# A change to a kernel

A Trainium2 kernel in raw Bass for eight cores. Each change is traced through the code before it is run; then its result is given, and at the end why.

## The inputs

From the reference program:

~~~python
kernel_name = 'mk_adaln_ffn_d4_seqx_r8_904e47'
~~~

The reference program's inputs, by name, type and shape, before any split over the cores:

~~~text
x: float32 [128, 32, 512]
cond_128: float32 [128, 128]
fside_S_0: float32 [32]
L0_cond_W0: float32 [128, 128]
L0_cond_b0: float32 [128]
L0_cond_W1: float32 [128, 128]
L0_cond_b1: float32 [128]
L0_cond_W2: float32 [128, 8]
L0_cond_b2: float32 [8]
L0_cond_weight: float32 [8, 32, 32, 1]
L0_cond_bias_k: float32 [8, 32]
L0_ffn_W: float32 [512, 512]
L0_ffn_bias: float32 [512]
L0_ffn_A: float32 [16, 16, 512]
L0_ffn_Bf: float32 [16, 512, 16]
L0_ffn_coeffs: float32 [16]
L0_ffn_scales: float32 [16]
L1_cond_weight: float32 [32, 8, 9]
L1_cond_c_weight: float32 [32, 128]
L1_ffn_router_w: float32 [4, 512]
L1_ffn_A: float32 [4, 16, 512]
L1_ffn_B: float32 [4, 512, 16]
L2_cond_W0: float32 [128, 128]
L2_cond_b0: float32 [128]
L2_cond_W1: float32 [128, 128]
L2_cond_b1: float32 [128]
L2_cond_W2: float32 [128, 8]
L2_cond_b2: float32 [8]
L2_cond_weight: float32 [8, 32, 32, 1]
L2_cond_bias_k: float32 [8, 32]
L2_ffn_weight: float32 [512, 512]
L2_ffn_bias: float32 [512]
L2_ffn_lora_A: float32 [3, 16, 512]
L2_ffn_lora_B: float32 [3, 512, 16]
L2_ffn_lora_start_indices: int32 [4]
L3_cond_weight: float32 [32, 8, 9]
L3_cond_c_weight: float32 [32, 128]
L3_ffn_inter_w: float32 [512, 2048]
L3_ffn_inter_b: float32 [2048]
L3_ffn_output_w: float32 [2048, 512]
L3_ffn_output_b: float32 [512]
~~~

## The kernel

This version passes the check below. Parts that the changes do not touch are left out, as marked.

~~~python
from contextlib import ExitStack
import numpy as np
import concourse.bass as bass
from concourse import mybir
F32 = mybir.dt.float32
F32R = mybir.dt.float32r
I32 = mybir.dt.int32
ALU = mybir.AluOpType
ACT = mybir.ActivationFunctionType
AXX = mybir.AxisListType.X
CORES = 8
P = 128
B_ALL, C, D = 128, 32, 512
B = B_ALL // CORES
ROWS = B * C
NB = P // C
T = B // NB
S = D // P
HALVES = 2
HR = ROWS // HALVES
HT = T // HALVES
# ... lines 22 to 26 left out
SHIFTS = 3
MK = 8
COND = 128
E0, R = 16, 16
ER = E0 * R // P
# ... lines 32 to 34 left out
R2 = E2 * R
# ... lines 36 to 41 left out
W0, W2 = 0, 1
PIECES = 2 + 2 * GROUPS
RAW_SLOTS, SPLIT_SLOTS, HID_SLOTS = 2, 4, 3
# ... lines 45 to 48 left out
def columns(*fields):
    at, n = {}, 0
    for name, width in fields:
        at[name] = slice(n, n + width)
        n += width
    return at, n
FIRST, FIRST_W = columns(
# ... lines 56 to 72 stand in the diff
    def __init__(self, eng, sem):
        self.eng, self.sem, self.n = eng, sem, 0
    def __call__(self, instruction):
        self.n += 1
        instruction.then_inc(self.sem, 1)
        self.eng.wait_ge(self.sem, self.n)
def program(nc, a, out):
    with ExitStack() as ctx:
        def sb(name, shape, dt=F32):
            return ctx.enter_context(nc.sbuf_tensor(name, shape, dt))
        def sem(name):
            return ctx.enter_context(nc.semaphore(name))
        def hi_lo(name, shape):
            return {part: sb(f"{name}_{part}", shape, F32R) for part in ("hi", "lo")}
        psum = ctx.enter_context(nc.psum_tensor("psum", [P, 8, 512], F32))
        first = sb("first_pack", [P, FIRST_W])
        mixp = sb("mix_pack", [P, MIXP_W])
        later = sb("later_pack", [P, LATER_W])
        lora = sb("lora_pack", [P, LORA_W])
        bands = sb("bands", [P, BANDS_W])
        ids = sb("ids", [R2, IDS_W], I32)
        merge = sb("merge_pack", [P, MERGE_W])
# ... lines 95 to 98 left out
        ones_r = sb("ones", [P, P], F32R)
# ... lines 100 to 103 left out
        att_tiles = sb("att_in_tile", [B, T, 2, MK])
        att = sb("att", [P, T, 2, MK])
# ... lines 106 to 113 left out
        mix = {n: sb(f"mix{n}", [P, T, P]) for n in (0, 2)}
        spread2 = sb("aggb_spread2", [R2, ROWS])
        ctxb = sb("context_bias", [P, 2, B])
        rows_all = sb("rows", [P, T * WIDE2])
        rows = rows_all[:, 0:T * D].rearrange("p (t d) -> p t d", t=T)
        z = rows_all[:].rearrange("p (t d) -> p t d", t=T)
        res = sb("residual", [P, B, S, C])
        act2 = hi_lo("turned", [P, S * ROWS])
        win = hi_lo("windows", [P, B, P + 2])
        raw = sb("piece_raw", [P, RAW_SLOTS, S, D])
        piece_all = {part: [sb(f"piece_{part}{n}", [P, S * (WIDE2 if n == W2 else D)], F32R)
# ... lines 125 to 133 stand in the diff
        gt = sb("above", [P, T, E1, E1])
        rank_of = sb("rank_of", [P, T, E1])
        top, den = sb("top_logit", [P, T]), sb("gate_sum", [P, T])
        gate = sb("gate", [P, T, E1])
# ... lines 138 to 144 stand in the diff
        count = sb("starts_passed", [R2, B])
# ... lines 146 to 154 stand in the diff
        att_placed, conv_turned = sem("att_placed"), sem("conv_turned")
        spread_done, z0_done, mixed0 = sem("spread_done"), sem("z0_done"), sem("mixed0")
        turned, convolved = sem("turned"), sem("convolved")
# ... lines 158 to 173 stand in the diff
        conv_based, gate_shifted, gated_done = sem("conv_based"), sem("gate_shifted"), sem("gated_done")
        att_ready, bias_split = sem("att_ready"), sem("bias_split")
# ... lines 176 to 183 stand in the diff
        rank_out = [merge[:, MERGE[f"Bf{e}"]] for e in range(ER)]
        scale = merge[:, MERGE["coef"]]
        condT = first[:, FIRST["condT"]]
        small_bands = bands[:], {k: v[:].rearrange("p n d f -> p (n d f)") for k, v in band.items()}
        small_loras = lora[:], {k: v[:] for k, v in low2.items()}
        small_a2 = (later[:, LATER["A2"]].rearrange("p (s f) -> p s f", s=S), {k: v[:, :, D:] for k, v in w2.items()})
        BANDS, A2S, LORAS = 1, 2, 3
        def bank_pair(h):
            return psum[:, 4 + 2 * h:6 + 2 * h, :].rearrange("p k (s r) -> p (k s) r", s=S // 2)
# ... lines 193 to 206 left out
        def midT_ps(h):
            return psum[0:R2, (7, 0)[h], 0:HR]
        def res_half(h):
            return res[:, h * HB:(h + 1) * HB].rearrange("p b s c -> p s b c")
        def input_part(v, k, h):
            return v[:].rearrange("p (s b c) -> p s b c", s=S, c=C)[:, 2 * k:2 * k + 2, h * HB:(h + 1) * HB]
        def by_batch(v):
            return v.rearrange("p (b c) -> p b c", c=C)
        def piece_part(part, n, q):
            return w2[part][:, q, 0:D] if n == W2 else piece[part][n % SPLIT_SLOTS][:, q]
        def half(h):
            return slice(h * HR, (h + 1) * HR)
        def tile(q):
            return slice(q * P, (q + 1) * P)
# ... lines 221 to 238 left out
        def _(sp):
            def load(name, dst):
                sp.dma_start(dst, a[name]).then_inc(loaded[name], 16)
# ... lines 242 to 244 left out
            def load_first(part):
                sp.dma_start(first[:, FIRST_PARTS[part]], a["first"][:, FIRST_PARTS[part]])\
                    .then_inc(loaded[part], 16)
            def load_merge(name):
                part = MERGE_PARTS[name]
                sp.dma_start(merge[:, part], a["merge"][:, part]).then_inc(loaded[name], 16)
            def load_x(h):
# ... lines 252 to 277 stand in the diff
            load_piece(down_piece(0))
            for n in range(4, PIECES):
                sp.wait_ge(piece_split, n - 2)
                load_piece(n)
            for s in range(S - 1):
                sp.wait_ge(out_done, s + 1)
                sp.dma_start(out[:, s], rows[:, s]).then_inc(out_stored, 16)
            for h in range(HALVES):
                sp.wait_ge(out_done, S + h)
                sp.dma_start(out[:, S - 1, half(h)], rows[:, S - 1, half(h)]).then_inc(out_stored, 16)
            sp.wait_ge(out_stored, 16 * (S + 1))
        @block.gpsimd
        def _(pool):
            link = Links(pool, pool_chain)
            nc.gpsimd.memset(ones, 1.0).then_inc(filled, 1)
            for part in ("hi", "lo"):
                for end in (0, P + 1):
# ... lines 295 to 306 stand in the diff
                    .then_inc(small_split, 1)
            def piece_low(n):
                for q in range(S):
                    pool.wait_ge(piece_hi, S * (n - 1) + q + 1)
                    part = {k: piece_part(k, n, q) for k in piece}
                    last = nc.gpsimd.tensor_tensor(part["lo"], raw[:, n % RAW_SLOTS, q], part["hi"].bitcast(F32),
# ... lines 313 to 319 stand in the diff
            pool.wait_ge(agg2_ready, 1)
            mixing_matrix(nc.gpsimd, 2)
            pool.wait_ge(bias_split, 1)
            bias_diagonal(nc.gpsimd, "hi").then_inc(diag_hi, 1)
            bias_diagonal(nc.gpsimd, "lo").then_inc(diag_lo, 1)
# ... lines 325 to 328 left out
            nc_sum(a2_sum[:], a2_sum[:], a2[:, 3], ALU.add).then_inc(a2_summed, 1)
            pool.wait_ge(x2_lo, 2 * HALVES)
# ... lines 331 to 333 left out
        def _(pe):
            def product(dst, lhsT, rhs, start=True, stop=True):
                return nc.tensor.matmul(dst, lhsT, rhs, start=start, stop=stop)
            TERMS = (("hi", "hi"), ("lo", "hi"), ("hi", "lo"))
            def turned_in(v, h):
                return {k: x[:].rearrange("p (s r) -> p s r", s=S)[:, :, half(h)] for k, x in v.items()}
# ... lines 340 to 343 left out
            def do_attention():
                pe.wait_ge(h_gelu, 2)
                for s, layer in enumerate((0, 2)):
                    last = product(psum[0:B, 2, s * MK:(s + 1) * MK], h1[:, s, :], first[:, FIRST[f"W2_{layer}"]])
                last.then_inc(att_done, 1)
# ... lines 349 to 414 stand in the diff
                    last = nc.tensor.transpose(win_ps(b // NB)[:, b % NB, :], res[:, b].rearrange("p s c -> p (s c)"),
                                               ident)
                    if b % NB == NB - 1:
                        last.then_inc(turned, 1)
            def do_conv(layer, q, terms=(0, 1, 2)):
                for n in terms:
                    i, j = TERMS[n]
                    pe.wait_ge(win_lo if j == "lo" else win_hi, T * layer + q + 1)
# ... lines 423 to 425 left out
                if 2 in terms:
                    last.then_inc(convolved, 1)
            def do_back(layer, q):
                pe.wait_ge(conv_based, T * layer + q + 1)
                for b in range(NB):
# ... lines 431 to 462 stand in the diff
            do_back(0, 0)
            do_conv(0, 2, (0, 1))
            do_back(0, 1)
            do_conv(0, 2, (2,))
            def do_feat(h):
                pe.wait_ge(conv_kept, HT * (h + 1))
# ... lines 469 to 531 left out
            pe.wait_ge(small_split, A2S)
# ... lines 533 to 535 left out
            pe.wait_ge(feat_kept, HALVES)
            do_z(1, (0,))
            do_delta(1)
# ... lines 539 to 555 stand in the diff
            do_adapters(1)
            do_conv(1, 0)
            do_turn(1, x3_done)
# ... lines 559 to 605 left out
                do_down(FK - 1, s).then_inc(summed, 1)
        @block.scalar
# ... lines 608 to 618 stand in the diff
                                                bias=first[:, FIRST[f"b{n}_{layer}"]])
                last.then_inc(h_gelu, 1)
# ... lines 621 to 652 stand in the diff
            act.wait_ge(bias_split, 1)
            for part, ready in (("hi", diag_hi), ("lo", diag_lo)):
                for t in range(T):
# ... lines 656 to 668 stand in the diff
                    act.wait_ge(down_done if n % 2 else up_done, FG * ((n - SPLIT_SLOTS - 2) // 2 + 1))
                for q in range(S):
                    nc.scalar.copy(piece_part("hi", n, q), raw[:, n % RAW_SLOTS, q]).then_inc(piece_hi, 1)
            def keep_conv(q):
                act.wait_ge(conv_turned, q + 1)
# ... lines 674 to 683 stand in the diff
                keep_win(0, q)
            small_high("lora", *small_loras)
# ... lines 686 to 709 left out
            def keep_z(t):
                act.wait_ge(z_done, t + 1)
                nc.scalar.copy(z[:, t, :].rearrange("p (i f) -> p i f", i=2), z_ps(t)).then_inc(z_kept, 1)
            def split_midT(h):
                act.wait_ge(midT_masked, h + 1)
                nc.scalar.copy(midS[0:R2, half(h)], midT[:, half(h)]).then_inc(midT_hi, 1)
            act.wait_ge(filled, 6)
# ... lines 717 to 719 left out
            split_x2(1)
# ... lines 721 to 727 stand in the diff
            piece_high(up_piece(0))
# ... lines 729 to 731 left out
            def conv3_high(q):
                act.wait_ge(conv_turned, T + q + 1)
                nc.scalar.copy(act2["hi"][:].rearrange("p (j r) -> p j r", j=S)[:, :, tile(q)]
                               .rearrange("p j (b o) -> p b j o", o=C), back_ps(q)).then_inc(conv3_hi, 1)
# ... lines 736 to 740 left out
            for f in range(FK):
# ... lines 742 to 744 left out
                nc.scalar.activation(hidden[:, f % 2], up_ps(f), ACT.Gelu_apprx_tanh,
                                     bias=later[:, LATER["interb"]][:, f:f + 1]).then_inc(gelu, 1)
# ... lines 747 to 749 left out
                nc.scalar.copy(hid["hi"][:, f % HID_SLOTS], hidden[:, f % 2]).then_inc(hid_hi, 1)
# ... lines 751 to 753 left out
        def _(dve):
# ... lines 755 to 773 stand in the diff
                    .unsqueeze(1).to_broadcast([P, T, 2, MK]), att[:], ALU.mult))
                link(nc.vector.tensor_reduce(aggb[:], bk_prod[:], AXX, ALU.add))
                link(nc.vector.tensor_copy(aggb_part["hi"][:], aggb[:]))
# ... lines 777 to 798 stand in the diff
                first[0:B, FIRST["b2"]].rearrange("p (n k) -> p n k", n=2), ALU.add))
# ... lines 800 to 807 stand in the diff
            link(nc.vector.tensor_tensor(att16[:], att16[:], att_sum[:].unsqueeze(2).to_broadcast([B, 2, MK]),
                                         ALU.mult))
            nc.vector.tensor_tensor(
# ... lines 811 to 835 stand in the diff
            for n in range(4):
                start = idf[:, IDS["starts"]][:, n:n + 1]
# ... lines 838 to 857 stand in the diff
                nc.vector.tensor_tensor(win["lo"][:, quad(q), 1:P + 1], win_ps(q),
                                        win["hi"][:, quad(q), 1:P + 1].bitcast(F32), ALU.subtract)\
                    .then_inc(win_lo, 1)
            def add_context(layer, q):
# ... lines 862 to 864 left out
                nc.vector.tensor_tensor(conv_pre[:, q % 2], conv_ps(q),
# ... lines 866 to 878 stand in the diff
            add_context(0, 0)
            dve.wait_ge(prod2_ready, 1)
            nc.vector.tensor_reduce(agg[:], prod, AXX, ALU.add).then_inc(agg2_ready, 1)
# ... lines 882 to 914 left out
            def x2(h):
# ... lines 916 to 919 left out
                for k in range(2):
# ... lines 921 to 923 left out
                    nc.vector.tensor_tensor(part["lo"], res_half(h)[:, 2 * k:2 * k + 2], part["hi"].bitcast(F32),
                                            ALU.subtract).then_inc(x2_lo, 1)
# ... lines 926 to 931 left out
            x2(1)
# ... lines 933 to 939 stand in the diff
                                        chosen[:, h * HB:(h + 1) * HB].unsqueeze(2).to_broadcast([R2, HB, C]),
                                        ALU.mult).then_inc(midT_masked, 1)
            def split_mid(h):
                dve.wait_ge(midT_hi, h + 1)
                nc.vector.tensor_tensor(midS[P // 2:P // 2 + R2, half(h)], midT[:, half(h)],
                                        midS[0:R2, half(h)].bitcast(F32), ALU.subtract).then_inc(midT_lo, 1)
            def x3(h):
                for s in range(S):
# ... lines 948 to 965 stand in the diff
            x3(1)
# ... lines 967 to 974 left out
                nc.vector.tensor_tensor(part["lo"], back_ps(q), part["hi"].bitcast(F32), ALU.subtract)\
# ... lines 976 to 984 left out
                nc.vector.tensor_tensor(hid["lo"][:, slot], hidden[:, f % 2], hid["hi"][:, slot].bitcast(F32),
                                        ALU.subtract).then_inc(hid_lo, 1)
# ... lines 987 to 998 left out
def shared_inputs(i):
# ... lines 1000 to 1004 left out
        for layer in (0, 2):
            f[f"b{n}_{layer}"] = i[f"L{layer}_cond_b{n}"].reshape(P, 1)
    f["b2"] = np.tile(np.concatenate([i["L0_cond_b2"], i["L2_cond_b2"]]), (P, 1))
    part = np.arange(P)
    f["cw1"], f["cw3"] = (np.tile(i[f"L{n}_cond_c_weight"].T, (1, S)) for n in (1, 3))
    f["fside"] = np.tile(i["fside_S_0"], S).reshape(P, 1)
# ... lines 1011 to 1026 left out
    later = {"bias0": i["L0_ffn_bias"].reshape(P, S), "bias2": i["L2_ffn_bias"].reshape(P, S),
# ... lines 1028 to 1035 left out
    bands = np.zeros((S, C, 2, SHIFTS, S, C), np.float32)
    for n, layer in enumerate((1, 3)):
# ... lines 1038 to 1050 left out
    pieces = [turned_weight(i["L0_ffn_W"]), turned_weight(i["L2_ffn_weight"])]
    for n in range(GROUPS):
        pieces += [up[n], down[n]]
    def pack(fields, at, rows=P):
# ... lines 1055 to 1058 left out
def core_inputs(i, shared, core):
    own = slice(core * B, (core + 1) * B)
    x = by_position(i["x"][own])
    f, at = shared["first"]
    fields = dict(f, condT=i["cond_128"][own].T)
    ids = np.concatenate([shared["starts"], np.arange(core * B, (core + 1) * B, dtype=np.int32)])
# ... lines 1065 to 1070 stand in the diff
    from concourse.bacc import Bacc
    from concourse.bass_utils import run_bass_kernel_spmd
    i = {n: np.asarray(v) for n, v in inputs.items()}
    shared = shared_inputs(i)
    maps = [{f"in_{n}": v for n, v in core_inputs(i, shared, core).items()} for core in range(CORES)]
# ... lines 1076 to 1080 left out
    got = run_bass_kernel_spmd(nc, maps, core_ids=list(range(CORES)))
    turned = [got.results[core]["out"].reshape(P, S, B, C) for core in range(CORES)]
    return np.concatenate([y.transpose(2, 3, 0, 1).reshape(B, C, D) for y in turned])
~~~

## The check

Each version is built for the chip and then run in the instruction-level simulator with its race detector on. The run must end, and the outputs must be finite and agree with the reference within bounds. A version can fail by a data race, a semaphore race, a deadlock, NaN or inf, wrong values, a read of memory that it has not written, or a refusal by the build. The simulator fills memory that was never written with NaN and refuses most reads of bytes that still belong to an earlier tile.

## Change 1, to the kernel above

~~~diff
--- before.py
+++ after.py
@@ -56,17 +56,17 @@
     ("condT", B), ("W0_0", P), ("W0_2", P), ("b0_0", 1), ("b0_2", 1), ("W1_0", P), ("W1_2", P), ("b1_0", 1),
     ("b1_2", 1), ("W2_0", MK), ("W2_2", MK), ("b2", 2 * MK), ("in_tile", T), ("place", P), ("cw1", P), ("cw3", P),
     ("fside", 1))
-FIRST_PARTS = {"first": slice(0, FIRST["W1_0"].start), "second": slice(FIRST["W1_0"].start, FIRST["cw1"].start),
-               "third": slice(FIRST["cw1"].start, FIRST_W)}
-MIXP, MIXP_W = columns(("mask", NB), ("bk0", MK), ("bk2", MK), ("wk0", C * MK), ("wk2", C * MK), ("ident", P),
+FIRST_PARTS = {"first": slice(0, FIRST["cw1"].start), "third": slice(FIRST["cw1"].start, FIRST_W)}
+MIXP, MIXP_W = columns(("mask", NB), ("bk0", MK), ("bk2", MK), ("wk0", C * MK), ("ident", P), ("wk2", C * MK),
                        ("adapter", 1), ("lower", E1 * E1))
+MIXP_PARTS = {"mix_a": slice(0, MIXP["wk2"].start), "mix_b": slice(MIXP["wk2"].start, MIXP_W)}
 MERGE, MERGE_W = columns(("coef", ER), ("scal", ER), ("Bf0", D), ("A0", D), ("Bf1", D), ("A1", D))
 MERGE_PARTS = {"merge0": slice(0, MERGE["A0"].stop), "merge1": slice(MERGE["Bf1"].start, MERGE_W)}
 LATER, LATER_W = columns(("bias0", S), ("bias2", S), ("outb", S), ("interb", FK), ("A1", S * NF1), ("A2", S * R2))
 LORA, LORA_W = columns(("B1", D), ("B2", D))
 BANDS_W = 2 * SHIFTS * P
 WIDE2 = D + R2
-WARM = 11
+WARM = 10
 SUM_W = 16
 IDS, IDS_W = columns(("starts", 4), ("batch", B))
 class Links:
@@ -125,9 +125,6 @@
                             for n in range(SPLIT_SLOTS)] for part in ("hi", "lo")}
         piece = {part: [t[:, 0:PIECE].rearrange("p (s f) -> p s f", s=S) for t in tiles]
                  for part, tiles in piece_all.items()}
-        low_rank = {part: {"A": tiles[-1][:, 0:ER * D].rearrange("p (e d) -> p e d", e=ER),
-                           "Bf": tiles[-1][:, ER * D:2 * ER * D].rearrange("p (e d) -> p e d", e=ER)}
-                    for part, tiles in piece_all.items()}
         w2 = {part: tiles[W2][:].rearrange("p (s f) -> p s f", s=S) for part, tiles in piece_all.items()}
         feat = sb("features", [P, T, NF1])
         ge = sb("not_below", [P, T, E1, E1])
@@ -138,7 +135,7 @@
         gated = sb("gated", [P, T, E1, R])
         gatedT = sb("gatedT", [P, ROWS], F32R)
         w_sum, a2_sum = sb("chunks_summed", [P, D]), sb("a2_summed", [P, R2])
-        sums = {n: sb(f"weight_sums{n}", [P, S + 1]) for n in (0, 2)}
+        sums = sb("weight_sums", [P, S + 1])
         midT = conv_pre[0:R2, 1].rearrange("p b m -> p (b m)")
         midS = sb("midT_split", [P, ROWS], F32R)
         idf = sb("ids_float", [R2, IDS_W])
@@ -146,9 +143,9 @@
         chosen = sb("adapter_chosen", [R2, B])
         hid = {part: sb(f"hidden_{part}", [P, HID_SLOTS, ROWS], F32R) for part in ("hi", "lo")}
         diag = {n: {part: t[:, n // 2] for part, t in hid.items()} for n in (0, 2)}
-        loaded = {n: sem(f"{n}_loaded") for n in ("first", "second", "third", "mixp", "merge0", "merge1",
+        loaded = {n: sem(f"{n}_loaded") for n in ("first", "third", "mix_a", "mix_b", "merge0", "merge1", "xr",
                                                   "x0", "x1", "later", "lora", "bands", "ids")}
-        w0_loaded = [sem(f"w0_loaded{q}") for q in range(S)]
+        w0_loaded = [sem(f"w0_loaded{n}") for n in range(2)]
         piece_loaded = [sem(f"piece_loaded{n}") for n in range(RAW_SLOTS)]
         out_stored = sem("out_stored")
         h_done, ctx_done, att_done, merged = sem("h_done"), sem("ctx_done"), sem("att_done"), sem("merged")
@@ -158,16 +155,16 @@
         feat_done, sums_done, gated_turned = sem("feat_done"), sem("sums_done"), sem("gated_turned")
         delta, z_done, mid_mixed = sem("delta"), sem("z_done"), sem("mid_mixed")
         mixed2, up_done, down_done, summed = sem("mixed2"), sem("up_done"), sem("down_done"), sem("out_summed")
-        a_hi, h_gelu, att_exp, spread_kept = sem("a_hi"), sem("h_gelu"), sem("att_exp"), sem("spread_kept")
+        h_gelu, att_exp, spread_kept = sem("h_gelu"), sem("att_exp"), sem("spread_kept")
         agg2_ready, prod2_ready, bias_added = sem("agg2_ready"), sem("prod2_ready"), sem("bias_added")
         w2_summed, a2_summed = sem("w2_summed"), sem("a2_summed")
-        w0_hi, x_hi, z0_kept, win_hi = sem("w0_hi"), sem("x_hi"), sem("z0_kept"), sem("win_hi")
+        w0_hi, x_hi, win_hi = sem("w0_hi"), sem("x_hi"), sem("win_hi")
         gate_exp, gatedT_hi, sums_kept = sem("gate_exp"), sem("gatedT_hi"), sem("sums_kept")
         x2_hi, z_kept, midT_hi = sem("x2_hi"), sem("z_kept"), sem("midT_hi")
         conv_kept, feat_kept, conv3_hi = sem("conv_kept"), sem("feat_kept"), sem("conv3_hi")
         gelu, hid_hi = sem("gelu"), sem("hid_hi")
         piece_hi, small_hi = sem("piece_hi"), sem("small_hi")
-        bf_hi, bf_lo, x_lo = sem("bf_hi"), sem("bf_lo"), sem("x_lo")
+        bf_scaled, x_lo = sem("bf_scaled"), sem("x_lo")
         ctx_kept, att_kept, att_shifted = sem("ctx_kept"), sem("att_kept"), sem("att_shifted")
         mix_ready, diag_hi, diag_lo = sem("mix_ready"), sem("bias_diagonal_hi"), sem("bias_diagonal_lo")
         w0_added, x1_done, win_lo = sem("w0_added"), sem("x1_done"), sem("win_lo")
@@ -176,8 +173,8 @@
         gatedT_lo, x2_done, x2_lo = sem("gatedT_lo"), sem("x2_done"), sem("x2_lo")
         midT_masked, midT_lo, x3_done = sem("midT_masked"), sem("midT_lo"), sem("x3_done")
         conv3_lo, hid_lo, out_done, chain = sem("conv3_lo"), sem("hid_lo"), sem("out_done"), sem("vector_chain")
-        filled, a_lo, w0_lo = sem("filled"), sem("a_lo"), sem("w0_lo")
-        small_split, w_summed, pool_chain = sem("small_split"), sem("w_summed"), sem("gpsimd_chain")
+        filled, w0_lo = sem("filled"), sem("w0_lo")
+        small_split, pool_chain = sem("small_split"), sem("gpsimd_chain")
         piece_split = sem("piece_split")
         ident = mixp[:, MIXP["ident"]]
         rank_in = [merge[:, MERGE[f"A{e}"]] for e in range(ER)]
@@ -252,26 +249,29 @@
                 x = a["xT"][:, h * S * HR:(h + 1) * S * HR]
                 sp.dma_start(res[:, h * HB:(h + 1) * HB].rearrange("p b s c -> p (b s c)"), x)\
                     .then_inc(loaded[f"x{h}"], 16)
-            def load_w0(q):
-                sp.dma_start(raw[:, W0, q], a["pieces"][W0][:, q * D:(q + 1) * D]).then_inc(w0_loaded[q], 16)
+            def load_mix(name):
+                part = MIXP_PARTS[name]
+                sp.dma_start(mixp[:, part], a["mixp"][:, part]).then_inc(loaded[name], 16)
+            def load_w0(n):
+                sp.dma_start(raw[:, W0, 2 * n:2 * n + 2].rearrange("p s f -> p (s f)"),
+                             a["pieces"][W0][:, 2 * n * D:2 * (n + 1) * D]).then_inc(w0_loaded[n], 16)
+            load_first("first")
             load_merge("merge0")
-            load_first("first")
-            load_first("second")
             load_merge("merge1")
-            load_x(0)
-            load_w0(0)
-            load_x(1)
-            for q in range(1, S):
-                load_w0(q)
-            load("mixp", mixp[:])
+            load_mix("mix_a")
+            load("xr", rows_all[:, 0:T * D])
+            for n in range(2):
+                load_w0(n)
+            for h in range(HALVES):
+                load_x(h)
+            load("bands", bands[:])
             load_first("third")
-            load("ids", ids[:])
             load("later", later[:])
-            load("bands", bands[:])
+            load_mix("mix_b")
             load_piece(W2)
             load("lora", lora[:])
+            load("ids", ids[:])
             sp.wait_ge(w0_lo, S)
-            sp.wait_ge(w_summed, 1)
             load_piece(up_piece(0))
             sp.wait_ge(piece_split, W2)
             sp.wait_ge(w2_summed, 1)
@@ -295,12 +295,6 @@
                     nc.gpsimd.memset(win[part][:, :, end:end + 1].bitcast(F32), 0.0).then_inc(filled, 1)
             nc.gpsimd.memset(midS[:].bitcast(F32), 0.0).then_inc(filled, 1)
             nc_sum = nc.gpsimd.tensor_tensor
-            pool.wait_ge(w0_added, 2)
-            link(nc_sum(w_sum[:], raw[:, W0, 0], raw[:, W0, 1], ALU.add))
-            pool.wait_ge(w0_added, 3)
-            link(nc_sum(w_sum[:], w_sum[:], raw[:, W0, 2], ALU.add))
-            pool.wait_ge(w0_added, 4)
-            nc_sum(w_sum[:], w_sum[:], raw[:, W0, 3], ALU.add).then_inc(w_summed, 1)
             def small_low(n, src, parts):
                 pool.wait_ge(small_hi, n)
                 nc.gpsimd.tensor_tensor(parts["lo"], src, parts["hi"].bitcast(F32), ALU.subtract)\
@@ -313,7 +307,9 @@
                                                    ALU.subtract)
                 last.then_inc(piece_split, 1)
             pool.wait_ge(mix_ready, 1)
+            pool.wait_ge(w0_lo, S)
             small_low(BANDS, *small_bands)
+            pool.wait_ge(loaded["mix_b"], 16)
             mixing_products(nc.gpsimd, 1, 2).then_inc(prod2_ready, 1)
             piece_low(W2)
             small_low(A2S, *small_a2)
@@ -349,66 +345,56 @@
             def keep_warm(n):
                 for _ in range(n):
                     product(psum[:, 7, 0:P], ones, ones)
-            def merge_term(e, n):
-                u, v = TERMS[n]
-                pe.wait_ge(a_lo if u == "lo" else a_hi, e + 1)
-                pe.wait_ge(bf_lo if v == "lo" else bf_hi, e + 1)
+            def merge_rank(e):
+                pe.wait_ge(bf_scaled, e + 1)
                 for q in range(S):
-                    last = product(psum[:, 4 + q, :], low_rank[u]["A"][:, e, q * P:(q + 1) * P],
-                                   low_rank[v]["Bf"][:, e, :], e == 0 and n == 0, e == ER - 1 and n == 2)
-                    if e == ER - 1 and n == 2:
+                    last = product(psum[:, 4 + q, :], rank_in[e][:, tile(q)], rank_out[e], e == 0, e == ER - 1)
+                    if e == ER - 1:
                         last.then_inc(merged, 1)
-            def spread_bias(layer, bank):
+            def spread_bias(layer, bank, alone):
                 pe.wait_ge(diag_hi, layer // 2 + 1)
                 product(psum[:, bank, :], ones_r[:], diag[layer]["hi"], True, False)
                 pe.wait_ge(diag_lo, layer // 2 + 1)
-                product(psum[:, bank, :], ones_r[:], diag[layer]["lo"], False, True)\
-                    .then_inc(spread_done, 1)
-            def do_sums(layer, bank):
-                if layer == 2:
-                    pe.wait_ge(w2_summed, 1)
-                    pe.wait_ge(a2_summed, 1)
-                else:
-                    pe.wait_ge(w_summed, 1)
-                for s in range(S + layer // 2):
+                return product(psum[:, bank, :], ones_r[:], diag[layer]["lo"], False, alone)
+            def do_sums(bank):
+                pe.wait_ge(w2_summed, 1)
+                pe.wait_ge(a2_summed, 1)
+                for s in range(S + 1):
                     w = w_sum[:, s * P:(s + 1) * P] if s < S else a2_sum[:]
                     last = product(psum[0:w.shape[1], bank, s * SUM_W:(s + 1) * SUM_W], w, ones[:, 0:SUM_W])
                 last.then_inc(sums_done, 1)
             pe.wait_ge(filled, 1)
             keep_warm(WARM)
-            for n in range(3):
-                merge_term(0, n)
             pe.wait_ge(loaded["first"], 16)
             hidden_layer(0, lambda s: condT)
-            merge_term(1, 0)
-            pe.wait_ge(loaded["second"], 16)
+            keep_warm(2)
             pe.wait_ge(h_gelu, 1)
             hidden_layer(1, lambda s: h0[:, s, :])
-            merge_term(1, 1)
+            keep_warm(2)
             do_attention()
-            merge_term(1, 2)
-            def do_z0(k, tiles):
-                for terms in ((0, 2), (1,)):
-                    for t in tiles:
-                        x = turned_in(act2, t // HT)
-                        for n in terms:
-                            i, j = TERMS[n]
-                            pe.wait_ge(w0_lo if i == "lo" else w0_hi, k + 1)
-                            pe.wait_ge(x_lo if j == "lo" else x_hi, 2 * (t // HT) + k // 2 + 1)
-                            last = product(psum[:, t, :], x[j][:, k, t % HT * P:(t % HT + 1) * P],
-                                           piece[i][W0][:, k], k == 0 and n == 0, k == S - 1 and n == 1)
-                        if k == S - 1 and n == 1:
-                            last.then_inc(z0_done, 1)
-            def do_mix0(h):
-                pe.wait_ge(z0_kept, HT * (h + 1))
-                if h:
-                    pe.wait_ge(bias_added, HALVES)
+            pe.wait_ge(loaded["merge0"], 16)
+            merge_rank(0)
+            pe.wait_ge(att_ready, 1)
+            product(psum[:, 3, 0:T * 2 * MK], first[0:B, FIRST["place"]],
+                    att_tiles[:].rearrange("p t n k -> p (t n k)")).then_inc(att_placed, 1)
+            pe.wait_ge(loaded["merge1"], 16)
+            merge_rank(1)
+            def do_mix0(s):
+                for t in range(T):
+                    last = product(psum[:, s, tile(t)], rows[:, t, tile(s)], mix[0][:, t, :], False, t == T - 1)
+                last.then_inc(mixed0, 1)
+            def do_z0(h, k, n):
+                i, j = TERMS[n]
+                pe.wait_ge(w0_lo if i == "lo" else w0_hi, k + 1)
+                pe.wait_ge(x_lo if j == "lo" else x_hi, k + 1)
                 for s in range(S):
-                    for t in range(HT):
-                        last = product(bank_pair(h)[:, s, t * P:(t + 1) * P],
-                                       rows[:, HT * h + t, s * P:(s + 1) * P], mix[0][:, HT * h + t, :])
-                    if s % 2:
-                        last.then_inc(mixed0, 1)
+                    if k == 0 and n == 0 and s % 2 == 0:
+                        pe.wait_ge(w0_added, 2 * h + s // 2 + 1)
+                    last = product(bank_pair(h)[:, s, :], piece[i][W0][:, k, tile(s)],
+                                   act2[j][:, k * ROWS + h * HR:k * ROWS + (h + 1) * HR],
+                                   k == 0 and n == 0 and s % 2 == 0, k == S - 1 and n == 2 and s % 2 == 1)
+                    if k == S - 1 and n == 2 and s % 2:
+                        last.then_inc(z0_done, 1)
             def do_turn(h, ready):
                 pe.wait_ge(ready, S * (h + 1))
                 for b in range(h * HB, (h + 1) * HB):
@@ -431,32 +417,29 @@
                     last = nc.tensor.transpose(back_ps(q)[:, b].rearrange("p j o -> p (j o)"),
                                                conv_pre[:, q % 2, b], ident)
                 last.then_inc(conv_turned, 1)
-            do_z0(0, range(HT))
-            pe.wait_ge(att_shifted, 1)
-            do_z0(0, range(HT, T))
-            do_z0(1, range(T))
-            pe.wait_ge(att_ready, 1)
-            pe.wait_ge(w0_added, 2)
-            product(psum[:, 4, 0:T * 2 * MK], first[0:B, FIRST["place"]],
-                    att_tiles[:].rearrange("p t n k -> p (t n k)")).then_inc(att_placed, 1)
-            do_z0(2, range(T))
+            pe.wait_ge(att_kept, 1)
+            for s in range(S):
+                spread_bias(0, s, False)
+            pe.wait_ge(mix_ready, 1)
+            pe.wait_ge(loaded["xr"], 16)
+            for s in range(S):
+                do_mix0(s)
+            for k in range(S):
+                for n in range(3):
+                    do_z0(0, k, n)
+            pe.wait_ge(x_lo, S)
             pe.wait_ge(loaded["third"], 16)
             for s in range(2):
-                last = product(psum[:, 5, s * B:(s + 1) * B], first[:, FIRST[("cw1", "cw3")[s]]], condT)
+                last = product(psum[:, 0, s * B:(s + 1) * B], first[:, FIRST[("cw1", "cw3")[s]]], condT)
             last.then_inc(ctx_done, 1)
-            pe.wait_ge(w0_added, S)
-            spread_bias(0, 6)
-            do_sums(0, 7)
-            do_z0(3, range(T))
-            pe.wait_ge(mix_ready, 1)
-            pe.wait_ge(ctx_kept, 1)
-            do_mix0(0)
-            pe.wait_ge(sums_kept, 1)
-            do_mix0(1)
+            for k in range(S):
+                for n in range(3):
+                    do_z0(1, k, n)
             do_turn(0, x1_done)
             pe.wait_ge(small_split, BANDS)
             pe.wait_ge(filled, 5)
             do_conv(0, 0, (0, 1))
+            pe.wait_ge(ctx_kept, 1)
             do_turn(1, x1_done)
             do_conv(0, 0, (2,))
             do_conv(0, 1)
@@ -539,17 +522,17 @@
             do_z(1, (1,))
             do_z(2)
             pe.wait_ge(x2_done, 2 * S)
-            spread_bias(2, 6)
-            do_sums(2, 4)
+            spread_bias(2, 6, True).then_inc(spread_done, 1)
+            do_sums(4)
             pe.wait_ge(mix_ready, 2)
             do_mid_mix(0)
             do_z(3)
-            pe.wait_ge(sums_kept, 2)
+            pe.wait_ge(sums_kept, 1)
             do_mix2(0, range(S - 1))
             do_mid_mix(1)
             do_mix2(0, range(S - 1, S))
             do_adapters(0)
-            pe.wait_ge(bias_added, 2 * HALVES)
+            pe.wait_ge(bias_added, HALVES)
             pe.wait_ge(spread_kept, 1)
             do_mix2(1, range(S))
             do_turn(0, x3_done)
@@ -608,11 +591,8 @@
         def _(act):
             act.wait_ge(filled, 1)
             nc.scalar.activation(scratch[:, 0:1], ones[:, 0:1], ACT.Gelu)
-            for e in range(ER):
-                act.wait_ge(loaded[f"merge{e}"], 16)
-                nc.scalar.copy(low_rank["hi"]["A"][:, e, :], rank_in[e]).then_inc(a_hi, 1)
             def gelu_layer(n):
-                act.wait_ge(loaded[("first", "second")[n]], 16)
+                act.wait_ge(loaded["first"], 16)
                 act.wait_ge(h_done, n + 1)
                 for s, layer in enumerate((0, 2)):
                     last = nc.scalar.activation((h0, h1)[n][:, s, :], psum[:, n, s * B:(s + 1) * B], ACT.Gelu,
@@ -621,32 +601,22 @@
             def w0_high(q):
                 act.wait_ge(w0_added, q + 1)
                 nc.scalar.copy(piece["hi"][W0][:, q], raw[:, W0, q]).then_inc(w0_hi, 1)
-            def x_high(k, h):
-                act.wait_ge(loaded[f"x{h}"], 16)
-                nc.scalar.copy(input_part(act2["hi"], k, h), res_half(h)[:, 2 * k:2 * k + 2]).then_inc(x_hi, 1)
+            def x_high(s):
+                act.wait_ge(mixed0, s + 1)
+                nc.scalar.copy(act2["hi"][:, s * ROWS:(s + 1) * ROWS], psum[:, s, :]).then_inc(x_hi, 1)
             gelu_layer(0)
             gelu_layer(1)
             nc.scalar.activation(scratch[:, 0:1], ones[:, 0:1], ACT.Exp)
-            x_high(0, 0)
-            x_high(1, 0)
-            w0_high(0)
             act.wait_ge(att_shifted, 1)
             nc.scalar.activation(att16[:], att16[:], ACT.Exp).then_inc(att_exp, 1)
-            x_high(0, 1)
-            w0_high(1)
-            x_high(1, 1)
-            w0_high(2)
-            w0_high(3)
             def keep_spread2(bank):
-                act.wait_ge(spread_done, 2)
+                act.wait_ge(spread_done, 1)
                 nc.scalar.copy(spread2[:], psum[0:R2, bank, :]).then_inc(spread_kept, 1)
-            def keep_sums(layer, bank):
-                act.wait_ge(sums_done, layer // 2 + 1)
-                kept = nc.scalar.copy(sums[layer][:, 0:S], psum[:, bank, 0:S * SUM_W]
-                                      .rearrange("p (s f) -> p s f", s=S)[:, :, 0])
-                if layer == 2:
-                    kept = nc.scalar.copy(sums[layer][0:R2, S:S + 1], psum[0:R2, bank, S * SUM_W:S * SUM_W + 1])
-                kept.then_inc(sums_kept, 1)
+            def keep_sums(bank):
+                act.wait_ge(sums_done, 1)
+                nc.scalar.copy(sums[:, 0:S], psum[:, bank, 0:S * SUM_W].rearrange("p (s f) -> p s f", s=S)[:, :, 0])
+                nc.scalar.copy(sums[0:R2, S:S + 1], psum[0:R2, bank, S * SUM_W:S * SUM_W + 1])\
+                    .then_inc(sums_kept, 1)
             def small_high(name, src, parts):
                 act.wait_ge(loaded[name], 16)
                 nc.scalar.copy(parts["hi"], src).then_inc(small_hi, 1)
@@ -656,13 +626,21 @@
                     last = nc.scalar.activation(diag[0][part][:, t * P:(t + 1) * P], ident, ACT.Copy,
                                                 scale=aggb_part[part][:, t, 0:1].bitcast(F32))
                 last.then_inc(ready, 1)
+            w0_high(0)
+            x_high(0)
+            w0_high(1)
+            x_high(1)
+            w0_high(2)
+            x_high(2)
+            x_high(3)
+            w0_high(3)
             def keep_win(layer, q):
                 act.wait_ge(turned, T * layer + q + 1)
                 nc.scalar.copy(win["hi"][:, quad(q), 1:P + 1], win_ps(q)).then_inc(win_hi, 1)
             def piece_high(n):
                 act.wait_ge(piece_loaded[n % RAW_SLOTS], 16 * ((n + 1) // RAW_SLOTS))
                 if n == W0 + SPLIT_SLOTS:
-                    act.wait_ge(z0_done, T)
+                    act.wait_ge(z0_done, 2 * HALVES)
                 elif n == W2 + SPLIT_SLOTS:
                     act.wait_ge(z_done, T)
                 elif n > W2 + SPLIT_SLOTS:
@@ -674,10 +652,6 @@
                 nc.scalar.copy(conv[:, :, tile(q)].rearrange("p j (b o) -> p b j o", o=C), back_ps(q))\
                     .then_inc(conv_kept, 1)
             small_high("bands", *small_bands)
-            keep_sums(0, 7)
-            for t in range(T):
-                act.wait_ge(z0_done, t + 1)
-                nc.scalar.copy(rows[:, t], psum[:, t, :]).then_inc(z0_kept, 1)
             piece_high(W2)
             small_high("later", *small_a2)
             for q in range(T):
@@ -721,7 +695,7 @@
             keep_z(1)
             keep_z(2)
             keep_spread2(6)
-            keep_sums(2, 4)
+            keep_sums(4)
             split_midT(0)
             keep_z(3)
             split_midT(1)
@@ -755,19 +729,11 @@
             link = Links(dve, chain)
             dve.wait_ge(loaded["merge0"], 16)
             link(nc.vector.tensor_tensor(scale, scale, merge[:, MERGE["scal"]], ALU.mult))
-            def split_merge(e):
+            def scale_rank(e):
                 dve.wait_ge(loaded[f"merge{e}"], 16)
-                nc.vector.tensor_scalar(low_rank["hi"]["Bf"][:, e], rank_out[e], scale[:, e:e + 1], None,
-                                        ALU.mult).then_inc(bf_hi, 1)
-                dve.wait_ge(a_hi, e + 1)
-                nc.vector.tensor_tensor(low_rank["lo"]["A"][:, e, :], rank_in[e],
-                                        low_rank["hi"]["A"][:, e, :].bitcast(F32), ALU.subtract).then_inc(a_lo, 1)
-                dve.wait_ge(bf_hi, e + 1)
-                nc.vector.scalar_tensor_tensor(out=low_rank["lo"]["Bf"][:, e], in0=rank_out[e],
-                                               scalar=scale[:, e:e + 1], in1=low_rank["hi"]["Bf"][:, e].bitcast(F32),
-                                               op0=ALU.mult, op1=ALU.subtract).then_inc(bf_lo, 1)
-            split_merge(0)
-            split_merge(1)
+                nc.vector.tensor_scalar(rank_out[e], rank_out[e], scale[:, e:e + 1], None, ALU.mult)\
+                    .then_inc(bf_scaled, 1)
+            scale_rank(0)
             def mixed_biases():
                 link(nc.vector.tensor_tensor(
                     bk_prod[:], mixp[:, MIXP["bk0"].start:MIXP["bk2"].stop].rearrange("p (n k) -> p n k", n=2)
@@ -777,22 +743,19 @@
                 nc.vector.tensor_tensor(aggb_part["lo"][:], aggb[:], aggb_part["hi"][:].bitcast(F32),
                                         ALU.subtract).then_inc(bias_split, 1)
             def add_low_rank(q):
-                dve.wait_ge(w0_loaded[q], 16)
+                dve.wait_ge(w0_loaded[q // 2], 16)
                 dve.wait_ge(merged, q + 1)
                 nc.vector.tensor_tensor(raw[:, W0, q], psum[:, 4 + q, :], raw[:, W0, q], ALU.add).then_inc(w0_added, 1)
             def weight_low(q):
                 dve.wait_ge(w0_hi, q + 1)
                 nc.vector.tensor_tensor(piece["lo"][W0][:, q], raw[:, W0, q], piece["hi"][W0][:, q].bitcast(F32),
                                         ALU.subtract).then_inc(w0_lo, 1)
-            def x_low(k, h):
-                dve.wait_ge(x_hi, 2 * h + k + 1)
-                nc.vector.tensor_tensor(input_part(act2["lo"], k, h), res_half(h)[:, 2 * k:2 * k + 2],
-                                        input_part(act2["hi"], k, h).bitcast(F32), ALU.subtract).then_inc(x_lo, 1)
-            x_low(0, 0)
-            add_low_rank(0)
-            x_low(1, 0)
-            weight_low(0)
-            dve.wait_ge(loaded["second"], 16)
+            def x_low(s):
+                dve.wait_ge(x_hi, s + 1)
+                part = slice(s * ROWS, (s + 1) * ROWS)
+                nc.vector.tensor_tensor(act2["lo"][:, part], psum[:, s, :], act2["hi"][:, part].bitcast(F32),
+                                        ALU.subtract).then_inc(x_lo, 1)
+            dve.wait_ge(loaded["first"], 16)
             dve.wait_ge(att_done, 1)
             link(nc.vector.tensor_tensor(
                 att16[:], psum[0:B, 2, 0:2 * MK].rearrange("p (n k) -> p n k", n=2),
@@ -800,8 +763,7 @@
             link(nc.vector.tensor_reduce(att_top[:], att16[:], AXX, ALU.max))
             nc.vector.tensor_tensor(att16[:], att16[:], att_top[:].unsqueeze(2).to_broadcast([B, 2, MK]),
                                     ALU.subtract).then_inc(att_shifted, 1)
-            x_low(0, 1)
-            add_low_rank(1)
+            scale_rank(1)
             dve.wait_ge(att_exp, 1)
             link(nc.vector.tensor_reduce(att_sum[:], att16[:], AXX, ALU.add))
             link(nc.vector.reciprocal(att_sum[:], att_sum[:]))
@@ -811,25 +773,24 @@
                 att_tiles[:], att16[:].unsqueeze(1).to_broadcast([B, T, 2, MK]),
                 first[0:B, FIRST["in_tile"]].unsqueeze(2).unsqueeze(3).to_broadcast([B, T, 2, MK]), ALU.mult)\
                 .then_inc(att_ready, 1)
-            weight_low(1)
-            x_low(1, 1)
-            add_low_rank(2)
-            weight_low(2)
-            add_low_rank(3)
-            weight_low(3)
             dve.wait_ge(att_placed, 1)
-            nc.vector.tensor_copy(att[:], psum[:, 4, 0:T * 2 * MK].rearrange("p (t n k) -> p t n k", t=T, n=2))\
+            nc.vector.tensor_copy(att[:], psum[:, 3, 0:T * 2 * MK].rearrange("p (t n k) -> p t n k", t=T, n=2))\
                 .then_inc(att_kept, 1)
-            dve.wait_ge(loaded["mixp"], 16)
+            dve.wait_ge(loaded["mix_a"], 16)
             dve.wait_ge(att_kept, 1)
             mixed_biases()
             link(mixing_products(nc.vector, 0, 0))
             link(nc.vector.tensor_reduce(agg[:], prod, AXX, ALU.add))
             mixing_matrix(nc.vector, 0)
-            dve.wait_ge(loaded["third"], 16)
-            dve.wait_ge(ctx_done, 1)
-            nc.vector.tensor_scalar(ctxb[:], psum[:, 5, 0:2 * B].rearrange("p (n b) -> p n b", n=2),
-                                    first[:, FIRST["fside"]], None, ALU.add).then_inc(ctx_kept, 1)
+            for q in range(S):
+                add_low_rank(q)
+            for q in range(2):
+                x_low(q)
+                weight_low(q)
+            x_low(2)
+            weight_low(2)
+            x_low(3)
+            weight_low(3)
             dve.wait_ge(loaded["ids"], 16)
             link(nc.vector.tensor_copy(idf[:], ids[:]))
             batch = idf[:, IDS["batch"]]
@@ -838,20 +799,24 @@
                 link(nc.vector.tensor_scalar(count[:], batch, start, None, ALU.is_ge) if n == 0 else
                      nc.vector.scalar_tensor_tensor(out=count[:], in0=batch, scalar=start, in1=count[:],
                                                     op0=ALU.is_ge, op1=ALU.add))
+            dve.wait_ge(loaded["mix_b"], 16)
             link(nc.vector.tensor_scalar(chosen[:], count[:], mixp[0:R2, MIXP["adapter"]], None, ALU.is_equal))
-            def add_mixed_bias(layer, h):
+            dve.wait_ge(ctx_done, 1)
+            nc.vector.tensor_scalar(ctxb[:], psum[:, 0, 0:2 * B].rearrange("p (n b) -> p n b", n=2),
+                                    first[:, FIRST["fside"]], None, ALU.add).then_inc(ctx_kept, 1)
+            def add_mixed_bias(h):
                 for s in range(S):
                     last = nc.vector.scalar_tensor_tensor(
                         out=res_half(h)[:, s], in0=by_batch(psum[:, 6, half(h)]),
-                        scalar=sums[layer][:, s:s + 1], in1=res_half(h)[:, s], op0=ALU.mult, op1=ALU.add)
+                        scalar=sums[:, s:s + 1], in1=res_half(h)[:, s], op0=ALU.mult, op1=ALU.add)
                 last.then_inc(bias_added, 1)
             def residual(h, s, bias, done):
-                nc.vector.scalar_tensor_tensor(out=res_half(h)[:, s], in0=by_batch(bank_pair(h)[:, s, :]),
-                                               scalar=later[:, LATER[bias]][:, s:s + 1], in1=res_half(h)[:, s],
-                                               op0=ALU.add, op1=ALU.add).then_inc(done, 1)
-            def x1(h, chunks):
-                for s in chunks:
-                    dve.wait_ge(mixed0, 2 * h + s // 2 + 1)
+                nc.vector.scalar_tensor_tensor(out=res_half(h)[:, s], in0=by_batch(bank_pair(h)[:, s, :]), scalar=later[:, LATER[bias]][:, s:s + 1],
+                                               in1=res_half(h)[:, s], op0=ALU.add, op1=ALU.add).then_inc(done, 1)
+            def x1(h):
+                dve.wait_ge(loaded[f"x{h}"], 16)
+                for s in range(S):
+                    dve.wait_ge(z0_done, 2 * h + s // 2 + 1)
                     residual(h, s, "bias0", x1_done)
             def split_win(layer, q):
                 dve.wait_ge(win_hi, T * layer + q + 1)
@@ -866,13 +831,8 @@
                                         ctxb[:, layer, quad(q)].unsqueeze(2).to_broadcast([P, NB, P]), ALU.add)\
                     .then_inc(conv_based, 1)
             dve.wait_ge(loaded["later"], 16)
-            dve.wait_ge(sums_kept, 1)
-            dve.wait_ge(spread_done, 1)
-            add_mixed_bias(0, 0)
-            add_mixed_bias(0, 1)
-            dve.wait_ge(bias_added, HALVES)
-            x1(0, range(S))
-            x1(1, range(S))
+            x1(0)
+            x1(1)
             dve.wait_ge(filled, 5)
             for q in range(T):
                 split_win(0, q)
@@ -933,7 +893,7 @@
             def mask_mid(h):
                 dve.wait_ge(mid_mixed, h + 1)
                 link(nc.vector.scalar_tensor_tensor(out=midT[:, half(h)], in0=spread2[:, half(h)],
-                                                    scalar=sums[2][0:R2, S:S + 1], in1=midT_ps(h), op0=ALU.mult,
+                                                    scalar=sums[0:R2, S:S + 1], in1=midT_ps(h), op0=ALU.mult,
                                                     op1=ALU.add))
                 nc.vector.tensor_tensor(midT[:, half(h)].rearrange("p (b o) -> p b o", o=C),
                                         midT[:, half(h)].rearrange("p (b o) -> p b o", o=C),
@@ -948,18 +908,17 @@
                     dve.wait_ge(mixed2, 2 * h + s // 2 + 1)
                     residual(h, s, "bias2", x3_done)
             dve.wait_ge(piece_loaded[W2], 16)
-            dve.wait_ge(sums_done, 1)
             nc.vector.tensor_reduce(w_sum[:], raw[:, W2].rearrange("p s f -> p f s"), AXX, ALU.add)\
                 .then_inc(w2_summed, 1)
-            dve.wait_ge(sums_kept, 2)
-            dve.wait_ge(spread_done, 2)
-            add_mixed_bias(2, 0)
-            add_mixed_bias(2, 1)
+            dve.wait_ge(sums_kept, 1)
+            dve.wait_ge(spread_done, 1)
+            add_mixed_bias(0)
+            add_mixed_bias(1)
             dve.wait_ge(spread_kept, 1)
             mask_mid(0)
             split_mid(0)
             mask_mid(1)
-            dve.wait_ge(bias_added, 2 * HALVES)
+            dve.wait_ge(bias_added, HALVES)
             x3(0)
             split_mid(1)
             split_win(1, 0)
@@ -1065,6 +1024,7 @@
     got = {n: v for n, v in shared.items() if n not in ("first", "starts")}
     got["first"] = np.concatenate([np.asarray(fields[name]).reshape(P, -1) for name in at], axis=1)
     got["ids"] = np.tile(ids.astype(np.int32), (R2, 1))
+    got["xr"] = x.reshape(T, NB, C, P, S).transpose(1, 2, 0, 4, 3).reshape(P, T * D)
     got["xT"] = x.transpose(2, 0, 3, 1).reshape(P, S * ROWS)
     return {n: np.ascontiguousarray(v) for n, v in got.items()}
 def kernel(**inputs):
~~~

### Trace

1. Hunks in order.
 - Constants: `FIRST_PARTS` loses "second". `MIXP` moves `ident` before `wk2` and gains parts `mix_a` and `mix_b`. `WARM` becomes 10.
 - Buffers: `low_rank` goes; `sums` is a single tile.
 - Semaphores: `w0_loaded` has 2 entries and `xr` is added. `a_hi`, `a_lo`, `bf_hi`, `bf_lo`, `z0_kept` and `w_summed` go; `bf_scaled` comes.
 - SP: new load order, `xr` into `rows_all`, W0 in two loads, `wait_ge(w_summed, 1)` removed.
 - Pool: the W0 sum is gone; waits on `w0_lo` and `mix_b` are added.
 - PE: fp32 `merge_rank`; bias and mix into banks 0-3; `do_z0` into banks 4-7; placement in bank 3; context in bank 0.
 - ACT: `x_high` reads banks 0-3; the W0 sums and the `rows` copies go.
 - DVE: `scale_rank`, `x_low` from PSUM, new order, layer-0 `add_mixed_bias` gone.
 - Layer 2: counts drop from 2 to 1. Host: `got["xr"]`.

2. Algebra. The old code formed W·x, mixed it, then added bias times W's column sums. The new code forms mixed x plus bias in bank s, then applies W. `ones_r` times `diag[0]` puts the bias of row t*128+p in column t*128+p on all partitions. W of that gives the column sum times the bias, so the two agree.

3. Is `xr` in the right layout? The line `x.transpose(2, 0, 3, 1)` feeding "p (b s c)" makes x [B, C, P, S]. Reshaped to (4,4,32,128,4) and transposed (1,2,0,4,3), partition is nb*32+c and column is t*512+s*128+p. Then `rows[:, t, tile(s)]` is 128 rows by the features of chunk s, and the product with `mix[0][:, t, :]` is features by rows at `tile(t)`. `x_high(s)` stores it at `s*ROWS`, which `do_z0` reads at `k*ROWS + h*HR`. Layout agrees.

4. Accumulation in banks 0-3. `spread_bias(0, s, False)` writes 512 columns with start True, then adds lo. `do_mix0(s)` uses start False for t=0..3, so each 128-column part adds. The Trainium skill's PSUM page says a matmul without the first flag adds where the bit is set, and that the last flag has no observable effect. A stop only on t=3 therefore loses nothing.

5. Accumulation in banks 4-7. In `do_z0(h, 0, 0)` s=0 starts bank 4+2h; s=1 does not start, finds the cleared bits and overwrites columns 256-511. s=2 and s=3 do the same in the next bank. Later k and n add: 12 products per half bank. Middle trip k=2, n=1 waits `w0_lo` 3 and `x_hi` 3. The last, k=3, n=2, increments `z0_done` at s=1 and s=3, giving 4 over both halves, matching `2 * HALVES` and x1's `2 * h + s // 2 + 1`.

6. Does `do_z0` overwrite low-rank products not yet added? h=0 waits `w0_added` 1 and 2, h=1 waits 3 and 4: exactly the reader of each bank 4, 5, 6, 7. The odd half of each bank follows the even half on the PE queue.

7. Reuse of banks 0-3 before the bias. Gelu reads of banks 0 and 1 precede `do_attention`, which waits `h_gelu` 2. Bank 2 is read by a linked DVE instruction and bank 3 by the `att_kept` copy; PE waits `att_kept` 1. That wait covers all four.

8. Do the mixed values get overwritten early? `pe.wait_ge(x_lo, S)` precedes the context products in bank 0; each `x_low(s)` waited `x_hi` s+1, so both readers have finished.

9. Context in bank 0 versus `do_turn(0)`. `ctx_kept` is awaited only before `do_turn(1)`. Could `win_ps(0)`, `win_ps(1)` or `conv_ps(0)` lie in bank 0 while DVE reads it? Their banks are left out. However, `do_turn(0, x1_done)` waits 4, and x1(0) follows the `ctxb` instruction in DVE's queue. The skill's PSUM page calls that queue strict FIFO, and its Vector page says the next op does not start until the pipe empties. On the printed lines the read is over by then, and later banks have the explicit wait. This remains the least certain place.

10. Merge. `rank_in` and `rank_out` are F32, both legal matmul operands. `merge_rank(0)` waits merge0 and `bf_scaled` 1. `merge_rank(1)` waits merge1 and `bf_scaled` 2. `scale` is made by a linked instruction. `coef`, `scal`, `Bf0` and `A0` lie in merge0; `Bf1` and `A1` in merge1. `merged` rises q by q on the e=1 pass. `keep_warm` in bank 7 precedes the first merge product.

11. Lost waits.
 - `raw` slot 0: Pool no longer reads it, so `w0_lo` S protects the reload (`w0_lo` itself needs `w0_hi`).
 - `w_sum`: its only writer is now DVE, its only reader the single `do_sums`.
 - `third` on DVE: `ctx_done` comes after PE waited for it.
 - `res`: x1 waits `loaded[f"x{h}"]`.
 - `rows`: PE waits `xr`, and `keep_z` writes only after PE's later `z_done`.
 - `ident` on ACT and PE: reached through `bias_split` and `mix_ready`, both after DVE's `mix_a` wait.
 - `wk2`: Pool waits `mix_b`. `adapter`: DVE waits `mix_b`.

12. Semaphore counts. `diag_hi` reaches 1 from ACT. Pool's increment needs `agg2_ready`, which follows `add_context(0, 0)` and hence a PE convolution after `spread_bias(0)`. The increments are therefore ordered. `spread_done`, `sums_done` and `sums_kept` now come once and `bias_added` twice; every printed wait (1, 1, 1, `HALVES`) matches.

13. Cycle search. Start: PE waits `att_ready`, DVE needs `att_exp`, ACT needs `att_shifted`, DVE needs `att_done`, already issued by PE. `scale_rank(1)` needs only a load. Next, PE waits diag and `mix_ready`, for which DVE needs only `att_kept` and `mix_a`. ACT alternates `w0_high` and `x_high`: `w0_added` comes from DVE before any `x_low`, and `mixed0` from PE before any `do_z0`. Pool's `w0_lo` wait needs no later Pool result. SP issues `ids`, `lora` and `mix_b` before its first wait, so DVE's `ids` wait ends.

14. Operands. `x_low` takes one PSUM and one SBUF input. PSUM writes are fp32. Moving widths are 128, 256 and 512, each within a bank. The two-chunk W0 destination is contiguous. SBUF shrinks.

15. Weighing. No certain fault emerges. The riskiest new access is the bank-0 context read by DVE; `pe.wait_ge(ctx_kept, 1)` covers `do_turn(1)` onward, and `x1_done` covers the earlier part through DVE's queue order. Unseen bank assignments leave a smaller chance of a race. The forecast is a pass.

Verdict before the run: it passes the check (chance of passing: 80 in 100).

### Result

The version passed the check.

## Why change 1 passed

A near version failed with a data race:

~~~text
PsumBankConflict: PSUM bank conflict (core 0): DVE READ(psum) and the earlier PE WRITE(psum) both use PSUM bank 4, partitions 0-31, and nothing orders them: the earlier instruction is PE instruction #120 and engine DVE is only synchronized with PE instructions through #103.
Prior Instruction I-378 :  PE Matmult wait:S[x_hi]>=2 out=[dt.float32@psum_set+2304:[[4096, 128], [1, 256]]] in=[dt.float32r@turned_hi_set+768:[[2048, 128], [1, 256]], dt.float32r@piece_lo0_set+512:[[2048, 128], [1, 128]]] start_tensor_calc=False stop_tensor_calc=False tile_size=(128, 128) tile_position=(0, 0) 
[cut]
~~~

From that version to this one (the hunks that bear on the fault; 3 others are left out):

~~~diff
--- before.py
+++ after.py
@@ -389,10 +389,10 @@
                 pe.wait_ge(x_lo if j == "lo" else x_hi, k + 1)
                 for s in range(S):
-                    if h == 0 and k == 0 and n == 0:
-                        pe.wait_ge(w0_added, s + 1)
-                    last = product(psum[:, 4 + s, half(h)], piece[i][W0][:, k, tile(s)],
+                    if k == 0 and n == 0 and s % 2 == 0:
+                        pe.wait_ge(w0_added, 2 * h + s // 2 + 1)
+                    last = product(bank_pair(h)[:, s, :], piece[i][W0][:, k, tile(s)],
                                    act2[j][:, k * ROWS + h * HR:k * ROWS + (h + 1) * HR],
-                                   k == 0 and n == 0, k == S - 1 and n == 2)
-                    if k == S - 1 and n == 2:
+                                   k == 0 and n == 0 and s % 2 == 0, k == S - 1 and n == 2 and s % 2 == 1)
+                    if k == S - 1 and n == 2 and s % 2:
                         last.then_inc(z0_done, 1)
             def do_turn(h, ready):
@@ -812,12 +811,12 @@
                         scalar=sums[:, s:s + 1], in1=res_half(h)[:, s], op0=ALU.mult, op1=ALU.add)
                 last.then_inc(bias_added, 1)
-            def residual(h, s, src, bias, done):
-                nc.vector.scalar_tensor_tensor(out=res_half(h)[:, s], in0=by_batch(src), scalar=later[:, LATER[bias]][:, s:s + 1],
+            def residual(h, s, bias, done):
+                nc.vector.scalar_tensor_tensor(out=res_half(h)[:, s], in0=by_batch(bank_pair(h)[:, s, :]), scalar=later[:, LATER[bias]][:, s:s + 1],
                                                in1=res_half(h)[:, s], op0=ALU.add, op1=ALU.add).then_inc(done, 1)
             def x1(h):
                 dve.wait_ge(loaded[f"x{h}"], 16)
                 for s in range(S):
-                    dve.wait_ge(z0_done, S * h + s + 1)
-                    residual(h, s, psum[:, 4 + s, half(h)], "bias0", x1_done)
+                    dve.wait_ge(z0_done, 2 * h + s // 2 + 1)
+                    residual(h, s, "bias0", x1_done)
             def split_win(layer, q):
                 dve.wait_ge(win_hi, T * layer + q + 1)
~~~

The easiest place to break was `x1(0)` on DVE reading the first half's sums while PE runs `do_z0(1, k, n)`. PE waits for no `x1_done` before that second half. `last = product(bank_pair(h)[:, s, :], ...` keeps it right: half 0 fills banks 4 and 5, half 1 fills banks 6 and 7. Inside a half, `dve.wait_ge(z0_done, 2 * h + s // 2 + 1)` waits for both chunks of a bank, because only odd `s` increments.

The near version wrote `psum[:, 4 + s, half(h)]`, so both halves shared every bank. Its message names a PE write at element 2304 = 4*512 + 256: bank 4, second half. Operand offsets 768 = 512 + 256 and 512 make it h=1, k=1, s=0, the `lo`,`hi` term. The DVE read of bank 4 is likely `residual(0, 0, psum[:, 4 + s, half(h)], ...)`, which waited for one `z0_done` only; the message does not name it.

The deciding rule is in the message and the Trainium skill's PSUM page: an access by two engines to one bank and quadrant collides even at different columns. The page says that on the chip this raises an error and can give wrong data; the near version was not run there.

The trace in hindsight. The forecast was right. Steps 5 and 6 decided it, with "bank 4+2h" and the `w0_added` waits, but step 6 tests only the low-rank readers. No step sets `x1(0)`, reading banks 4 and 5, against `do_z0(1)`, writing 6 and 7; step 15 ranks bank 0 first instead.

Step 14 is false: "Moving widths are 128, 256 and 512"; the moved placement product is 4*2*8 = 64 wide and the context product 16. Step 9 overstates the rule in "the next op does not start until the pipe empties": the Vector page adds that an op not held starts earlier. Step 1 is false for one count in "counts drop from 2 to 1": the `bias_added` wait drops from `2 * HALVES` to `HALVES`, which is 4 to 2.

Step 9 left the unseen `win_ps` and `conv_ps` banks open, and step 13 rested on the unseen `load_piece` body. The pass settles those doubts in the simulator only.

To carry over. When an accumulation is split into halves that one engine drains while PE fills the next, check that the halves lie in different PSUM banks or quadrants, and that each drain waits for every chunk sharing its bank and quadrant.
